# Hand-synchronised five-engine kernel for quantised cross-attention followed by a gated LoRA feed-forward: first full version

A Trainium2 kernel in raw Bass, reviewed for correctness before it was run.

## The reference

~~~python
import numpy as np
import jax
import jax.numpy as jnp
def _softmax(x, axis=-1):
    return jax.nn.softmax(x, axis=axis)
def _gelu(x):
    return jax.nn.gelu(x, approximate=True)
def _silu(x):
    return jax.nn.silu(x)
def _sigmoid(x):
    return jax.nn.sigmoid(x)
def _layernorm(x, axis=-1, eps=1e-05):
    m = jnp.mean(x, axis=axis, keepdims=True)
    v = jnp.var(x, axis=axis, keepdims=True)
    return (x - m) / jnp.sqrt(v + eps)
def _scatter_add(tgt, idx, src, axis=0):
    return tgt.at[idx].add(src)
def _segment_sum(src, seg, n):
    return jax.ops.segment_sum(src, seg, n)
kernel_name = 'mk_xattn_ffn_d1_seqx_r4_6b7252'
def setup_inputs(seed: int=0):
    np.random.seed(seed)
    _w = jnp.asarray
    def _rec_inputs():
        import jax
        import jax.numpy as jnp
        _rk = jax.random.key(seed)
        x = -0.000125 + 0.9999 * jax.random.normal(jax.random.fold_in(_rk, 1), (2, 512, 1024), jnp.float32)
        _lenS = 512 - jax.random.randint(jax.random.fold_in(_rk, 7), (2,), 0, max(1, 512 // 4) + 1, jnp.int32)
        _lenS2 = 1024 - jax.random.randint(jax.random.fold_in(_rk, 8), (2,), 0, max(1, 1024 // 4) + 1, jnp.int32)
        _ctx_4096P = jax.random.normal(jax.random.fold_in(_rk, 11), (2, 16, 1024), jnp.float32)
        _ctx_4096c = jax.random.dirichlet(jax.random.fold_in(_rk, 511), 0.3 * jnp.ones((16,), jnp.float32), (2, 1024))
        _ctx_4096t = jnp.einsum('bsk,bkd->bsd', _ctx_4096c, _ctx_4096P)
        _ctx_4096t = _ctx_4096t * jax.lax.rsqrt(jnp.mean(jnp.square(_ctx_4096t)) + 1e-12) * 0.953939
        ctx_4096 = -5.72187e-05 + 0.999849 * (_ctx_4096t + 0.3 * jax.random.normal(jax.random.fold_in(_rk, 611), (2, 1024, 1024), jnp.float32))
        return (x, ctx_4096)
    x, ctx_4096 = _rec_inputs()
    def _L0_xattn_setup():
        import jax, jax.numpy as jnp
        import numpy as np
        QMIN = 0.0
        QMAX = 255.0
        def fake_quant(x, scale, zp):
            s = scale.reshape(())
            z = zp.reshape(())
            q = jnp.clip(jnp.round(x / s + z), QMIN, QMAX)
            return (q - z) * s
        key = jax.random.key(seed)
        k1, k2 = jax.random.split(key)
        B, M, K, N = (4, 512, 1024, 1024)
        x1 = jax.random.normal(k1, (B, M, K), dtype=jnp.float32)
        x2 = jax.random.normal(k2, (B, K, N), dtype=jnp.float32)
        x1_scale = jnp.full((1,), 8.0 / 255.0, dtype=jnp.float32)
        x1_zp = jnp.full((1,), 128.0, dtype=jnp.float32)
        x2_scale = jnp.full((1,), 8.0 / 255.0, dtype=jnp.float32)
        x2_zp = jnp.full((1,), 128.0, dtype=jnp.float32)
        return {'x1': x1, 'x2': x2, 'x1_scale': x1_scale, 'x1_zp': x1_zp, 'x2_scale': x2_scale, 'x2_zp': x2_zp}
    _L0_xattn_all = _L0_xattn_setup()
    _L0_xattn_in = {k: v for k, v in _L0_xattn_all.items() if k in ('x1_scale', 'x1_zp', 'x2_scale', 'x2_zp')}
    del _L0_xattn_all
    def _L0_ffn_setup():
        import jax, jax.numpy as jnp
        import numpy as np
        B, S, D_IN, D_OUT = (2, 512, 1024, 1024)
        E, K, R = (8, 2, 16)
        SCALING = 32.0 / 16.0
        key = jax.random.key(seed)
        ks = jax.random.split(key, 6)
        x = jax.random.normal(ks[0], (B, S, D_IN), dtype=jnp.float32)
        gate_w = jax.random.normal(ks[1], (E, D_IN), dtype=jnp.float32) * 0.02
        base_w = jax.random.normal(ks[2], (D_OUT, D_IN), dtype=jnp.float32) * 0.02
        base_b = jax.random.normal(ks[3], (D_OUT,), dtype=jnp.float32) * 0.02
        lora_A = jax.random.normal(ks[4], (E, R, D_IN), dtype=jnp.float32) * 0.02
        lora_B = jax.random.normal(ks[5], (E, D_OUT, R), dtype=jnp.float32) * 0.02
        return {'x': x, 'gate_w': gate_w, 'base_w': base_w, 'base_b': base_b, 'lora_A': lora_A, 'lora_B': lora_B}
    _L0_ffn_all = _L0_ffn_setup()
    _L0_ffn_in = {k: v for k, v in _L0_ffn_all.items() if k in ('gate_w', 'base_w', 'base_b', 'lora_A', 'lora_B')}
    del _L0_ffn_all
    return {'x': x, 'ctx_4096': ctx_4096, 'L0_xattn_x1_scale': _L0_xattn_in['x1_scale'], 'L0_xattn_x1_zp': _L0_xattn_in['x1_zp'], 'L0_xattn_x2_scale': _L0_xattn_in['x2_scale'], 'L0_xattn_x2_zp': _L0_xattn_in['x2_zp'], 'L0_ffn_gate_w': _L0_ffn_in['gate_w'], 'L0_ffn_base_w': _L0_ffn_in['base_w'], 'L0_ffn_base_b': _L0_ffn_in['base_b'], 'L0_ffn_lora_A': _L0_ffn_in['lora_A'], 'L0_ffn_lora_B': _L0_ffn_in['lora_B']}
def reference(x, ctx_4096, L0_xattn_x1_scale, L0_xattn_x1_zp, L0_xattn_x2_scale, L0_xattn_x2_zp, L0_ffn_gate_w, L0_ffn_base_w, L0_ffn_base_b, L0_ffn_lora_A, L0_ffn_lora_B):
    import jax
    import jax.numpy as jnp
    def _L0_xattn_ref(x1, x2, x1_scale, x1_zp, x2_scale, x2_zp):
        import jax, jax.numpy as jnp
        import numpy as np
        QMIN = 0.0
        QMAX = 255.0
        def fake_quant(x, scale, zp):
            s = scale.reshape(())
            z = zp.reshape(())
            q = jnp.clip(jnp.round(x / s + z), QMIN, QMAX)
            return (q - z) * s
        q1 = fake_quant(x1, x1_scale, x1_zp)
        q2 = fake_quant(x2, x2_scale, x2_zp)
        return jnp.matmul(q1, q2)
    def _L0_ffn_ref(x, gate_w, base_w, base_b, lora_A, lora_B):
        import jax, jax.numpy as jnp
        import numpy as np
        B, S, D_IN, D_OUT = (2, 512, 1024, 1024)
        E, K, R = (8, 2, 16)
        SCALING = 32.0 / 16.0
        gate_logits = jnp.einsum('bsd,ed->bse', x, gate_w)
        weights, selected = jax.lax.top_k(gate_logits, K)
        weights = jax.nn.softmax(weights.astype(jnp.float32), axis=2).astype(x.dtype)
        result = jnp.einsum('bsd,od->bso', x, base_w) + base_b
        w_full = jnp.sum(jax.nn.one_hot(selected, E, dtype=x.dtype) * weights[..., None], axis=2)
        low = jnp.einsum('bsd,erd->ebsr', x, lora_A)
        lora_out = jnp.einsum('ebsr,eor,bse->bso', low, lora_B, w_full)
        result = result + SCALING * lora_out
        return result
    x = x + _L0_xattn_ref(_layernorm(x, axis=-1), ctx_4096, L0_xattn_x1_scale, L0_xattn_x1_zp, L0_xattn_x2_scale, L0_xattn_x2_zp)
    x = x + _L0_ffn_ref(_layernorm(x, axis=-1), L0_ffn_gate_w, L0_ffn_base_w, L0_ffn_base_b, L0_ffn_lora_A, L0_ffn_lora_B)
    return x
_drawn_inputs = setup_inputs
def setup_inputs(seed=0):
    import zlib
    import numpy as np
    out = dict(_drawn_inputs(seed))
    spreads = {}
    factors = {'L0_ffn_gate_w': 8.0, 'L0_ffn_base_b': 64.0, 'L0_ffn_lora_A': 8.0, 'L0_ffn_lora_B': 8.0}
    for name, (base, spread) in spreads.items():
        noise = np.random.default_rng([zlib.crc32(name.encode()), seed]).standard_normal(out[name].shape)
        drawn = base * np.exp(spread * noise) if base else spread * noise
        out[name] = jnp.asarray(drawn.astype(out[name].dtype))
    for name, factor in factors.items():
        out[name] = (out[name] * factor).astype(out[name].dtype)
    return out
~~~

## The kernel

A first version; none has passed the check yet.

The kernel fuses layernorm, 8-bit fake quantisation, the integer-valued bf16 attention matmul, a second layernorm and the top-2 LoRA feed-forward into one program with hand-placed semaphores. Zero points other than 128 are handled by column-sum and row-sum corrections, and the row part is added after the second layernorm because that norm ignores it. The fp32 projections run as three float32r products of high and low halves. Context, weight and LoRA loads stream through a five-slot ring, and each engine's work is interleaved by hand so that the two batches overlap.

~~~python
from contextlib import ExitStack
import concourse.bass as bass
from concourse import mybir
F32 = mybir.dt.float32
F32R = mybir.dt.float32r
BF16 = mybir.dt.bfloat16
U32 = mybir.dt.uint32
ALU = mybir.AluOpType
ACT = mybir.ActivationFunctionType
P = 128
HALF = 512
QMAX = 255.0
CENTRE = 128.0
ROUND = 1.5 * 2.0 ** 23
EPS = 1e-5
SCALING = 2.0
RING = 5
def xattn_ffn(nc, x, ctx, scales, w_t, ag_t, b_t, base_b, out):
    NB, S, D = x.shape
    S2 = ctx.shape[1]
    TILES = NB * S // P
    TPB = S // P
    KT = D // P
    CT = S2 // P
    AG = ag_t.shape[1] // KT
    ER = b_t.shape[0]
    E = AG - ER
    R = ER // E
    assert ER == P and D == 2 * HALF and CT == KT
    x_d = x.rearrange("b (t p) d -> (b t) p d", p=P)
    out_d = out.rearrange("b (t p) d -> (b t) p d", p=P)
    ctx_d = ctx.rearrange("b (k p) d -> (b k) p d", p=P)
    w_d = w_t.rearrange("(k p) o -> k p o", p=P)
    with ExitStack() as stack:
        def sb(name, shape, dt):
            return stack.enter_context(nc.sbuf_tensor(name, shape, dt))
        def psum(name, shape, dt=F32):
            return stack.enter_context(nc.psum_tensor(name, shape, dt))
        def sem(name):
            return stack.enter_context(nc.semaphore(name))
        x_sb = sb("x_sb", [P, TILES, D], F32)
        ring = sb("ring", [P, RING, KT * AG], F32)
        c2 = sb("c2", [P, CT, D], BF16)
        w_hi = sb("w_hi", [P, KT, D], F32R)
        w_lo = sb("w_lo", [P, KT, D], F32R)
        ag_hi = sb("ag_hi", [P, KT, AG], F32R)
        ag_lo = sb("ag_lo", [P, KT, AG], F32R)
        b_hi = sb("b_hi", [P, D], F32R)
        b_lo = sb("b_lo", [P, D], F32R)
        y = sb("y", [P, D], F32)
        yt_hi = sb("yt_hi", [P, 2, KT, P], F32R)
        yt_lo = sb("yt_lo", [P, 2, KT, P], F32R)
        xq = sb("xq", [P, 2, D], F32)
        c1 = sb("c1", [P, 2, D], BF16)
        c1t = sb("c1t", [P, 4, KT, P], BF16)
        zfix = sb("zfix", [P, D], F32)
        bias = sb("bias", [P, D], F32)
        csum = sb("csum", [P, D], F32R)
        ident_f = sb("ident_f", [P, P], F32)
        ident_b = sb("ident_b", [P, P], BF16)
        ones_b = sb("ones_b", [P, P], BF16)
        ones_r = sb("ones_r", [P, P], F32R)
        iota = sb("iota", [P, E], F32)
        low_w = sb("low_w", [P, ER], F32)
        lt_hi = sb("lt_hi", [P, P], F32R)
        lt_lo = sb("lt_lo", [P, P], F32R)
        q_in = sb("q_in", [P, 4], F32)
        q_rec = sb("q_rec", [P, 4], F32)
        q_d = sb("q_d", [P, 4], F32)
        q_ss = sb("q_ss", [P, 4], F32)
        stats = sb("stats", [P, 2, 6], F32)
        mv = sb("mv", [P, 2, TILES, 2], F32)
        ve = sb("ve", [P, 2, TILES], F32)
        ln_v = sb("ln_v", [P, 2, TILES], F32)
        r0 = sb("r0", [P, 2, TILES], F32)
        r_n = sb("r_n", [P, 2, TILES], F32)
        r_h = sb("r_h", [P, 2, TILES], F32)
        rstd = sb("rstd", [P, 2, TILES], F32)
        rowsum = sb("rowsum", [P, TILES], F32)
        rowfix = sb("rowfix", [P, TILES], F32)
        lg = sb("lg", [P, E], F32)
        top = sb("top", [P, 8], F32)
        top_i = sb("top_i", [P, 8], U32)
        top_f = sb("top_f", [P, 2], F32)
        ex = sb("ex", [P, 1], F32)
        den = sb("den", [P, 1], F32)
        wts = sb("wts", [P, 2], F32)
        hot = sb("hot", [P, 3, E], F32)
        ps_even = [psum(f"ps_even{h}", [P, HALF]) for h in range(2)]
        ps_odd = [psum(f"ps_odd{h}", [P, HALF]) for h in range(2)]
        ps_att = [psum(f"ps_att{h}", [P, HALF]) for h in range(2)]
        ps_t = psum("ps_t", [P, HALF])
        ps_g = psum("ps_g", [P, HALF])
        ffn_bank = [ps_even, ps_odd]
        def att_bank(t):
            return ps_odd if t < TPB and t % 2 else ps_att
        ps_tb = ps_t[:, :].bitcast(BF16)
        low_t = ps_g[:, 256:256 + P]
        x_in = [sem(f"x_in{t}") for t in range(TILES)]
        ring_in = [sem(f"ring_in{r}") for r in range(RING)]
        q_loaded = sem("q_loaded")
        bias_in = sem("bias_in")
        stored = sem("stored")
        consts = sem("consts")
        q_ready = sem("q_ready")
        dve_step = sem("dve_step")
        pool_step = sem("pool_step")
        var_ready = [sem(f"var_ready{i}") for i in range(2)]
        logv_ready = [sem(f"logv_ready{i}") for i in range(2)]
        r0_ready = [sem(f"r0_ready{i}") for i in range(2)]
        xn_ready = sem("xn_ready")
        xrelu_ready = sem("xrelu_ready")
        xround_ready = sem("xround_ready")
        c1_ready = sem("c1_ready")
        c1t_psum = sem("c1t_psum")
        c1t_ready = sem("c1t_ready")
        crelu_ready = sem("crelu_ready")
        cround_ready = sem("cround_ready")
        c2_ready = sem("c2_ready")
        csum_ready = sem("csum_ready")
        colsum_psum = sem("colsum_psum")
        zfix_ready = sem("zfix_ready")
        att_done = sem("att_done")
        att_taken = sem("att_taken")
        x1_ready = sem("x1_ready")
        y_ready = sem("y_ready")
        xb_ready = sem("xb_ready")
        yt_psum = sem("yt_psum")
        yhi_ready = sem("yhi_ready")
        ylo_ready = sem("ylo_ready")
        ag_hi_ready = sem("ag_hi_ready")
        ag_ready = sem("ag_ready")
        whi_ready = sem("whi_ready")
        wlo_ready = sem("wlo_ready")
        bhi_ready = sem("bhi_ready")
        blo_ready = sem("blo_ready")
        ag_done = sem("ag_done")
        top_ready = sem("top_ready")
        ex_ready = sem("ex_ready")
        loww_ready = sem("loww_ready")
        lowt_psum = sem("lowt_psum")
        lthi_ready = sem("lthi_ready")
        ltlo_ready = sem("ltlo_ready")
        ffn_done = sem("ffn_done")
        rowfix_ready = sem("rowfix_ready")
        out_ready = sem("out_ready")
        ss, ssd1, ssd2, ssdd = (q_ss[:, i:i + 1] for i in range(4))
        loads = [("c", k) for k in range(CT)] + [("a", 0)] + [("w", k) for k in range(KT)] + [("b", 0)] \
            + [("c", CT + k) for k in range(CT)]
        at = {key: i for i, key in enumerate(loads)}
        def slot(key):
            return ring[:, at[key] % RING, 0:(KT * AG if key[0] == "a" else D)]
        def arrived(eng, key):
            eng.wait_ge(ring_in[at[key] % RING], 16 * (at[key] // RING + 1))
        block = stack.enter_context(nc.Block())
        @block.sync
        def _(sp):
            for i, s in enumerate(scales):
                sp.dma_start(q_in[:, i:i + 1], s.rearrange("(a b) -> a b", a=1).broadcast_to([P, 1])).then_inc(q_loaded, 16)
            def load_x(t):
                sp.dma_start(x_sb[:, t, :], x_d[t]).then_inc(x_in[t], 16)
            def load_ring(key):
                i = at[key]
                if i >= RING:
                    kind, k = loads[i - RING]
                    if kind == "c":
                        sp.wait_ge(c2_ready, k + 1)
                    elif kind == "w":
                        sp.wait_ge(wlo_ready, k + 1)
                    elif kind == "a":
                        sp.wait_ge(ag_ready, 1)
                    else:
                        sp.wait_ge(blo_ready, 1)
                kind, k = key
                src = ctx_d[k] if kind == "c" else w_d[k] if kind == "w" else ag_t if kind == "a" else b_t
                sp.dma_start(slot(key), src).then_inc(ring_in[i % RING], 16)
            load_x(0)
            load_x(1)
            for k in range(CT):
                load_ring(("c", k))
                if k == 3:
                    load_x(2)
                if k == 5:
                    load_x(3)
            load_ring(("a", 0))
            for k in range(KT):
                load_ring(("w", k))
            load_ring(("b", 0))
            sp.dma_start(bias[:, :], base_b.rearrange("(a d) -> a d", a=1).broadcast_to([P, D])).then_inc(bias_in, 16)
            for t in range(TPB, TILES):
                load_x(t)
            for k in range(CT):
                load_ring(("c", CT + k))
            for t in range(TILES):
                for h in range(2):
                    cols = slice(h * HALF, (h + 1) * HALF)
                    sp.wait_ge(out_ready, 2 * t + h + 1)
                    sp.dma_start(out_d[t][:, cols], x_sb[:, t, cols]).then_inc(stored, 16)
            sp.wait_ge(stored, 32 * TILES)
        @block.gpsimd
        def _(pool):
            steps = [0]
            def chain(ins):
                steps[0] += 1
                ins.then_inc(pool_step, 1)
                pool.wait_ge(pool_step, steps[0])
            chain(pool.memset(ident_f[:, :], 0.0))
            pool.affine_select(out=ident_f[:, :], in_=ident_f[:, :], compare_op=ALU.not_equal, fill=1.0, base=0,
                               pattern=[[-1, P]], channel_multiplier=1).then_inc(consts, 1)
            pool.wait_ge(consts, 1)
            pool.tensor_copy(ident_b[:, :], ident_f[:, :]).then_inc(consts, 1)
            pool.memset(ones_b[:, :], 1.0).then_inc(consts, 1)
            pool.memset(ones_r[:, :].bitcast(F32), 1.0).then_inc(consts, 1)
            for e in range(E):
                pool.memset(iota[:, e:e + 1], float(e)).then_inc(consts, 1)
            def finish_context(k):
                pool.wait_ge(cround_ready, k + 1)
                if k >= CT:
                    pool.wait_ge(att_done, TPB)
                pool.tensor_scalar(c2[:, k % CT, :], slot(("c", k)), -(ROUND + CENTRE), 1.0,
                                   ALU.add, ALU.mult).then_inc(c2_ready, 1)
            def sum_context():
                pool.wait_ge(c2_ready, 2 * CT)
                for k in range(1, CT):
                    a = c2[:, 0, :] if k == 1 else csum[:, :].bitcast(F32)
                    ins = pool.tensor_tensor(csum[:, :], a, c2[:, k, :], ALU.add)
                    if k < CT - 1:
                        chain(ins)
                ins.then_inc(csum_ready, 1)
            def add_zfix(t):
                pool.wait_ge(att_taken, 2 * t + 2)
                pool.wait_ge(zfix_ready, 2 * (t // TPB) + 2)
                pool.tensor_tensor(x_sb[:, t, :], x_sb[:, t, :], zfix[:, :], ALU.add).then_inc(x1_ready, 1)
            def add_bias(t):
                if t == 0:
                    pool.wait_ge(bias_in, 16)
                pool.wait_ge(y_ready, t + 1)
                pool.tensor_tensor(x_sb[:, t, :], x_sb[:, t, :], bias[:, :], ALU.add).then_inc(xb_ready, 1)
            for k in range(CT):
                finish_context(k)
            for t in range(TPB):
                add_zfix(t)
            add_bias(0)
            add_bias(1)
            for k in range(CT):
                finish_context(CT + k)
            sum_context()
            add_bias(2)
            add_bias(3)
            for t in range(TPB, TILES):
                add_zfix(t)
                add_bias(t)
        @block.scalar
        def _(act):
            def first_guess(ln, t):
                act.wait_ge(var_ready[ln], t + 1)
                act.activation(ln_v[:, ln, t:t + 1], ve[:, ln, t:t + 1], ACT.Ln).then_inc(logv_ready[ln], 1)
                act.wait_ge(logv_ready[ln], t + 1)
                act.activation(r0[:, ln, t:t + 1], ln_v[:, ln, t:t + 1], ACT.Exp,
                               scale=-0.5).then_inc(r0_ready[ln], 1)
            def relu_x(t):
                act.wait_ge(q_ready, 1)
                act.wait_ge(xn_ready, t + 1)
                act.activation(xq[:, t % 2, :], xq[:, t % 2, :], ACT.Relu, bias=q_in[:, 1:2],
                               scale=q_rec[:, 0:1]).then_inc(xrelu_ready, 1)
            def integers_x(t):
                act.wait_ge(xround_ready, t + 1)
                if t >= 2:
                    act.wait_ge(c1t_psum, t - 1)
                act.activation(c1[:, t % 2, :], xq[:, t % 2, :], ACT.Copy, bias=-(ROUND + CENTRE),
                               accum_out=rowsum[:, t:t + 1]).then_inc(c1_ready, 1)
                act.wait_ge(c1_ready, t + 1)
                act.mul(rowfix[:, t:t + 1], rowsum[:, t:t + 1], ssd2).then_inc(rowfix_ready, 1)
            def take_c1t(t):
                act.wait_ge(c1t_psum, t + 1)
                if t >= 4:
                    act.wait_ge(att_done, t - 3)
                act.activation(c1t[:, t % 4].rearrange("p k m -> p (k m)"), ps_tb, ACT.Copy).then_inc(c1t_ready, 1)
            def relu_context(k):
                act.wait_ge(q_ready, 1)
                arrived(act, ("c", k))
                act.activation(slot(("c", k)), slot(("c", k)), ACT.Relu, bias=q_in[:, 3:4],
                               scale=q_rec[:, 2:3]).then_inc(crelu_ready, 1)
            def zero_point_columns(b):
                act.wait_ge(colsum_psum, b + 1)
                if b == 1:
                    act.wait_ge(x1_ready, TPB)
                for h in range(2):
                    bank = ps_even[h] if b == 0 else ps_att[h]
                    act.activation(zfix[:, h * HALF:(h + 1) * HALF], bank[:, :], ACT.Identity, bias=ssdd,
                                   scale=ssd1).then_inc(zfix_ready, 1)
            def split_w_hi(k):
                arrived(act, ("w", k))
                act.activation(w_hi[:, k, :], slot(("w", k)), ACT.Copy).then_inc(whi_ready, 1)
            def split_b_hi():
                arrived(act, ("b", 0))
                act.activation(b_hi[:, :], slot(("b", 0)), ACT.Copy).then_inc(bhi_ready, 1)
            def split_ag_hi():
                arrived(act, ("a", 0))
                act.activation(ag_hi[:, :, :].rearrange("p k n -> p (k n)"), slot(("a", 0)), ACT.Copy).then_inc(ag_hi_ready, 1)
            def split_y_hi(t, g):
                act.wait_ge(yt_psum, 2 * t + g + 1)
                if t >= 2:
                    act.wait_ge(ffn_done, t - 1)
                act.activation(yt_hi[:, t % 2, 4 * g:4 * g + 4, :].rearrange("p k m -> p (k m)"), ps_t[:, :],
                               ACT.Copy).then_inc(yhi_ready, 1)
            def exp_gate(t):
                act.wait_ge(top_ready, t + 1)
                act.activation(ex[:, :], top[:, 0:1], ACT.Exp, bias=top[:, 1:2], scale=-1.0).then_inc(ex_ready, 1)
            def split_low_hi(t):
                act.wait_ge(lowt_psum, t + 1)
                if t >= 1:
                    act.wait_ge(ffn_done, t)
                act.activation(lt_hi[:, :], low_t, ACT.Copy).then_inc(lthi_ready, 1)
            first_guess(0, 0)
            relu_x(0)
            first_guess(0, 1)
            relu_x(1)
            integers_x(0)
            take_c1t(0)
            relu_context(0)
            integers_x(1)
            take_c1t(1)
            for k in range(1, 6):
                relu_context(k)
            first_guess(0, 2)
            relu_x(2)
            relu_context(6)
            integers_x(2)
            take_c1t(2)
            relu_context(7)
            first_guess(0, 3)
            relu_x(3)
            integers_x(3)
            take_c1t(3)
            zero_point_columns(0)
            split_ag_hi()
            split_w_hi(0)
            first_guess(1, 0)
            split_w_hi(1)
            split_y_hi(0, 0)
            split_y_hi(0, 1)
            for k in range(2, KT):
                split_w_hi(k)
            split_b_hi()
            exp_gate(0)
            first_guess(1, 1)
            split_low_hi(0)
            split_y_hi(1, 0)
            split_y_hi(1, 1)
            for k in range(CT):
                relu_context(CT + k)
            exp_gate(1)
            first_guess(1, 2)
            split_low_hi(1)
            split_y_hi(2, 0)
            split_y_hi(2, 1)
            first_guess(0, 4)
            relu_x(4)
            integers_x(4)
            take_c1t(4)
            zero_point_columns(1)
            for t in range(2, TILES):
                exp_gate(t)
                split_low_hi(t)
                if t + 3 < TILES:
                    first_guess(0, t + 3)
                    relu_x(t + 3)
                    integers_x(t + 3)
                    take_c1t(t + 3)
                if t + 1 < TILES:
                    first_guess(1, t + 1)
                    split_y_hi(t + 1, 0)
                    split_y_hi(t + 1, 1)
        @block.vector
        def _(dve):
            steps = [0]
            def chain(ins):
                steps[0] += 1
                ins.then_inc(dve_step, 1)
                dve.wait_ge(dve_step, steps[0])
            def quant_constants():
                dve.wait_ge(q_loaded, 64)
                dve.reciprocal(q_rec[:, :], q_in[:, :]).then_inc(q_ready, 1)
                chain(dve.tensor_scalar(q_d[:, :], q_in[:, :], -1.0, CENTRE, ALU.mult, ALU.add))
                chain(dve.tensor_tensor(ss, q_in[:, 0:1], q_in[:, 2:3], ALU.mult))
                chain(dve.tensor_tensor(ssd1, ss, q_d[:, 1:2], ALU.mult))
                chain(dve.tensor_tensor(ssd2, ss, q_d[:, 3:4], ALU.mult))
                dve.tensor_scalar(ssdd, ssd1, q_d[:, 3:4], float(S2), ALU.mult, ALU.mult).then_inc(q_ready, 1)
            def variance(ln, t):
                if ln == 0:
                    dve.wait_ge(x_in[t], 16)
                else:
                    dve.wait_ge(x1_ready, t + 1)
                for h in range(2):
                    ins = dve.bn_stats(stats[:, h, :], x_sb[:, t, h * HALF:(h + 1) * HALF])
                    chain(ins)
                chain(dve.bn_aggr(mv[:, ln, t, :], stats[:, :, :].rearrange("p a b -> p (a b)")))
                dve.tensor_scalar(ve[:, ln, t:t + 1], mv[:, ln, t, 1:2], EPS, None, ALU.add).then_inc(var_ready[ln], 1)
            def sharpen(ln, t):
                v, r = ve[:, ln, t:t + 1], r0[:, ln, t:t + 1]
                dve.wait_ge(r0_ready[ln], t + 1)
                chain(dve.scalar_tensor_tensor(out=r_n[:, ln, t:t + 1], in0=r, scalar=r, in1=v,
                                               op0=ALU.mult, op1=ALU.mult))
                chain(dve.tensor_scalar(r_h[:, ln, t:t + 1], r_n[:, ln, t:t + 1], -0.5, 1.5, ALU.mult, ALU.add))
                chain(dve.tensor_tensor(rstd[:, ln, t:t + 1], r_h[:, ln, t:t + 1], r, ALU.mult))
            def normalise_x(t):
                sharpen(0, t)
                if t >= 2:
                    dve.wait_ge(c1_ready, t - 1)
                dve.tensor_scalar(xq[:, t % 2, :], x_sb[:, t, :], mv[:, 0, t, 0:1], rstd[:, 0, t:t + 1],
                                  ALU.subtract, ALU.mult).then_inc(xn_ready, 1)
            def round_x(t):
                dve.wait_ge(xrelu_ready, t + 1)
                dve.tensor_scalar(xq[:, t % 2, :], xq[:, t % 2, :], QMAX, ROUND, ALU.min,
                                  ALU.add).then_inc(xround_ready, 1)
            def round_context(k):
                dve.wait_ge(crelu_ready, k + 1)
                dve.tensor_scalar(slot(("c", k)), slot(("c", k)), QMAX, ROUND, ALU.min,
                                  ALU.add).then_inc(cround_ready, 1)
            def add_attention(t):
                dve.wait_ge(att_done, t + 1)
                if t == 0:
                    dve.wait_ge(q_ready, 2)
                for h in range(2):
                    cols = slice(h * HALF, (h + 1) * HALF)
                    ins = dve.scalar_tensor_tensor(out=x_sb[:, t, cols], in0=att_bank(t)[h][:, :], scalar=ss,
                                                   in1=x_sb[:, t, cols], op0=ALU.mult, op1=ALU.add)
                    ins.then_inc(att_taken, 1)
            def normalise_x1(t):
                sharpen(1, t)
                if t >= 1:
                    dve.wait_ge(yt_psum, 2 * t)
                dve.tensor_scalar(y[:, :], x_sb[:, t, :], mv[:, 1, t, 0:1], rstd[:, 1, t:t + 1],
                                  ALU.subtract, ALU.mult).then_inc(y_ready, 1)
            def split_y_lo(t, g):
                dve.wait_ge(yhi_ready, 2 * t + g + 1)
                ks = slice(4 * g, 4 * g + 4)
                dve.tensor_tensor(yt_lo[:, t % 2, ks, :].rearrange("p k m -> p (k m)"), ps_t[:, :],
                                  yt_hi[:, t % 2, ks, :].rearrange("p k m -> p (k m)").bitcast(F32),
                                  ALU.subtract).then_inc(ylo_ready, 1)
            def split_w_lo(k):
                dve.wait_ge(whi_ready, k + 1)
                dve.tensor_tensor(w_lo[:, k, :], slot(("w", k)), w_hi[:, k, :].bitcast(F32),
                                  ALU.subtract).then_inc(wlo_ready, 1)
            def split_ag_lo():
                dve.wait_ge(ag_hi_ready, 1)
                dve.tensor_tensor(ag_lo[:, :, :].rearrange("p k n -> p (k n)"), slot(("a", 0)),
                                  ag_hi[:, :, :].rearrange("p k n -> p (k n)").bitcast(F32),
                                  ALU.subtract).then_inc(ag_ready, 1)
            def split_b_lo():
                dve.wait_ge(bhi_ready, 1)
                dve.tensor_tensor(b_lo[:, :], slot(("b", 0)), b_hi[:, :].bitcast(F32),
                                  ALU.subtract).then_inc(blo_ready, 1)
            def top_logits(t):
                dve.wait_ge(ag_done, t + 1)
                chain(dve.tensor_copy(lg[:, :], ps_g[:, ER:AG]))
                dve.max(top[:, :], lg[:, :]).then_inc(top_ready, 1)
                dve.wait_ge(top_ready, t + 1)
                chain(dve.max_index(top_i[:, :], top[:, :], lg[:, :]))
                chain(dve.tensor_copy(top_f[:, :], top_i[:, 0:2]))
            def weigh_low(t):
                dve.wait_ge(ex_ready, t + 1)
                chain(dve.tensor_scalar(den[:, :], ex[:, :], 1.0, 1.0 / SCALING, ALU.add, ALU.mult))
                chain(dve.reciprocal(wts[:, 0:1], den[:, :]))
                chain(dve.tensor_tensor(wts[:, 1:2], wts[:, 0:1], ex[:, :], ALU.mult))
                for i in range(2):
                    chain(dve.tensor_scalar(hot[:, i, :], iota[:, :], top_f[:, i:i + 1], wts[:, i:i + 1],
                                            ALU.is_equal, ALU.mult))
                chain(dve.tensor_tensor(hot[:, 2, :], hot[:, 0, :], hot[:, 1, :], ALU.add))
                if t >= 1:
                    dve.wait_ge(lowt_psum, t)
                dve.tensor_tensor(low_w[:, :].rearrange("p (e r) -> p e r", e=E),
                                  ps_g[:, 0:ER].rearrange("p (e r) -> p e r", e=E),
                                  hot[:, 2, :].unsqueeze(2).broadcast_to([P, E, R]), ALU.mult).then_inc(loww_ready, 1)
            def split_low_lo(t):
                dve.wait_ge(lthi_ready, t + 1)
                dve.tensor_tensor(lt_lo[:, :], low_t, lt_hi[:, :].bitcast(F32), ALU.subtract).then_inc(ltlo_ready, 1)
            def finish_tile(t):
                dve.wait_ge(ffn_done, t + 1)
                dve.wait_ge(xb_ready, t + 1)
                dve.wait_ge(rowfix_ready, t + 1)
                for h in range(2):
                    cols = slice(h * HALF, (h + 1) * HALF)
                    dve.scalar_tensor_tensor(out=x_sb[:, t, cols], in0=ffn_bank[t % 2][h][:, :],
                                             scalar=rowfix[:, t:t + 1], in1=x_sb[:, t, cols],
                                             op0=ALU.add, op1=ALU.add).then_inc(out_ready, 1)
            quant_constants()
            variance(0, 0)
            normalise_x(0)
            variance(0, 1)
            round_x(0)
            normalise_x(1)
            round_x(1)
            for k in range(4):
                round_context(k)
            variance(0, 2)
            round_context(4)
            round_context(5)
            normalise_x(2)
            variance(0, 3)
            round_x(2)
            round_context(6)
            normalise_x(3)
            round_context(7)
            round_x(3)
            add_attention(0)
            add_attention(1)
            split_ag_lo()
            variance(1, 0)
            split_w_lo(0)
            normalise_x1(0)
            add_attention(2)
            split_w_lo(1)
            split_y_lo(0, 0)
            split_y_lo(0, 1)
            split_w_lo(2)
            add_attention(3)
            for k in range(3, KT):
                split_w_lo(k)
            split_b_lo()
            top_logits(0)
            variance(1, 1)
            weigh_low(0)
            normalise_x1(1)
            split_low_lo(0)
            split_y_lo(1, 0)
            split_y_lo(1, 1)
            finish_tile(0)
            for k in range(CT):
                round_context(CT + k)
            top_logits(1)
            variance(1, 2)
            weigh_low(1)
            normalise_x1(2)
            split_low_lo(1)
            split_y_lo(2, 0)
            split_y_lo(2, 1)
            variance(0, 4)
            normalise_x(4)
            round_x(4)
            finish_tile(1)
            for t in range(2, TILES):
                if t + 2 < TILES:
                    add_attention(t + 2)
                if t + 3 < TILES:
                    variance(0, t + 3)
                top_logits(t)
                weigh_low(t)
                split_low_lo(t)
                if t + 3 < TILES:
                    normalise_x(t + 3)
                    round_x(t + 3)
                if t + 1 < TILES:
                    variance(1, t + 1)
                    normalise_x1(t + 1)
                    split_y_lo(t + 1, 0)
                    split_y_lo(t + 1, 1)
                finish_tile(t)
        @block.tensor
        def _(pe):
            t_bank_free = [None]
            def wait_t_bank():
                if t_bank_free[0] is not None:
                    pe.wait_ge(*t_bank_free[0])
            def transpose_c1(t):
                wait_t_bank()
                pe.wait_ge(c1_ready, t + 1)
                for k in range(KT):
                    ins = pe.transpose(ps_tb[:, k * P:(k + 1) * P], c1[:, t % 2, k * P:(k + 1) * P], ident_b[:, :])
                ins.then_inc(c1t_psum, 1)
                t_bank_free[0] = (c1t_ready, t + 1)
            def transpose_y(t, g):
                wait_t_bank()
                pe.wait_ge(y_ready, t + 1)
                for k in range(4 * g, 4 * g + 4):
                    ins = pe.transpose(ps_t[:, (k % 4) * P:(k % 4 + 1) * P], y[:, k * P:(k + 1) * P], ident_f[:, :])
                ins.then_inc(yt_psum, 1)
                t_bank_free[0] = (ylo_ready, 2 * t + g + 1)
            def attention(t, k):
                pe.wait_ge(c2_ready, CT * (t // TPB) + k + 1)
                if k == 0:
                    pe.wait_ge(c1t_ready, t + 1)
                    if 2 <= t < TPB:
                        pe.wait_ge(att_taken, 2 * t - 2)
                    if t == TPB:
                        pe.wait_ge(zfix_ready, 4)
                    if t > TPB:
                        pe.wait_ge(att_taken, 2 * t)
                for h in range(2):
                    ins = pe.matmul(att_bank(t)[h][:, :], c1t[:, t % 4, k, :], c2[:, k, h * HALF:(h + 1) * HALF],
                                    start=(k == 0), stop=(k == CT - 1))
                if k == CT - 1:
                    ins.then_inc(att_done, 1)
            def column_sums(b):
                if b == 1:
                    pe.wait_ge(csum_ready, 1)
                    pe.wait_ge(att_taken, 2 * TPB)
                    for h in range(2):
                        ins = pe.matmul(ps_att[h][:, :], ones_r[:, :], csum[:, h * HALF:(h + 1) * HALF],
                                        start=True, stop=True)
                    ins.then_inc(colsum_psum, 1)
            def column_sums_of(k):
                for h in range(2):
                    ins = pe.matmul(ps_even[h][:, :], ones_b[:, :], c2[:, k, h * HALF:(h + 1) * HALF],
                                    start=(k == 0), stop=(k == CT - 1))
                if k == CT - 1:
                    ins.then_inc(colsum_psum, 1)
            def low_and_gate(t):
                pe.wait_ge(ylo_ready, 2 * t + 2)
                if t == 0:
                    pe.wait_ge(ag_ready, 1)
                else:
                    pe.wait_ge(ltlo_ready, t)
                for k in range(KT):
                    h, l = yt_hi[:, t % 2, k, :], yt_lo[:, t % 2, k, :]
                    pe.matmul(ps_g[:, 0:AG], h, ag_hi[:, k, :], start=(k == 0), stop=False)
                    pe.matmul(ps_g[:, 0:AG], h, ag_lo[:, k, :], start=False, stop=False)
                    ins = pe.matmul(ps_g[:, 0:AG], l, ag_hi[:, k, :], start=False, stop=(k == KT - 1))
                ins.then_inc(ag_done, 1)
            def base(t, k):
                if t == 0:
                    pe.wait_ge(wlo_ready, k + 1)
                if k == 0:
                    if t == 0:
                        pe.wait_ge(zfix_ready, 2)
                    elif t == 1:
                        pe.wait_ge(att_taken, 2 * TPB)
                    else:
                        pe.wait_ge(out_ready, 2 * (t - 1))
                for a, b in ((yt_hi, w_hi), (yt_hi, w_lo), (yt_lo, w_hi)):
                    for h in range(2):
                        pe.matmul(ffn_bank[t % 2][h][:, :], a[:, t % 2, k, :], b[:, k, h * HALF:(h + 1) * HALF],
                                  start=(k == 0 and a is yt_hi and b is w_hi), stop=False)
            def transpose_low(t):
                pe.wait_ge(loww_ready, t + 1)
                pe.transpose(low_t, low_w[:, :], ident_f[:, :]).then_inc(lowt_psum, 1)
            def lora(t):
                pe.wait_ge(ltlo_ready, t + 1)
                if t == 0:
                    pe.wait_ge(blo_ready, 1)
                for h in range(2):
                    cols = slice(h * HALF, (h + 1) * HALF)
                    bank = ffn_bank[t % 2][h][:, :]
                    pe.matmul(bank, lt_hi[:, :], b_hi[:, cols], start=False, stop=False)
                    pe.matmul(bank, lt_hi[:, :], b_lo[:, cols], start=False, stop=False)
                    ins = pe.matmul(bank, lt_lo[:, :], b_hi[:, cols], start=False, stop=True)
                ins.then_inc(ffn_done, 1)
            pe.wait_ge(consts, 4)
            transpose_c1(0)
            transpose_c1(1)
            for k in range(CT):
                attention(0, k)
                attention(1, k)
                column_sums_of(k)
            transpose_c1(2)
            for k in range(CT):
                attention(2, k)
            transpose_c1(3)
            for k in range(CT):
                attention(3, k)
            transpose_y(0, 0)
            transpose_y(0, 1)
            for t in range(TILES):
                low_and_gate(t)
                for k in range(KT):
                    base(t, k)
                    if t + 1 < TILES and k == 3:
                        transpose_y(t + 1, 0)
                    if t + 1 < TILES and k == 5:
                        transpose_y(t + 1, 1)
                    if k == 4:
                        transpose_low(t)
                    if k == 6 and 1 <= t <= TPB:
                        transpose_c1(t + TPB - 1)
                    if k == 6 and t == 1:
                        column_sums(1)
                lora(t)
                if 1 <= t <= TPB:
                    for k in range(CT):
                        attention(t + TPB - 1, k)
_SCALES = ("L0_xattn_x1_scale", "L0_xattn_x1_zp", "L0_xattn_x2_scale", "L0_xattn_x2_zp")
def kernel(**inputs):
    import numpy as _np
    import concourse.bacc as _bacc
    from concourse import mybir as _mybir
    from concourse.bass_utils import run_bass_kernel_spmd as _run
    x = _np.ascontiguousarray(inputs["x"])
    d = x.shape[-1]
    gate_w = _np.asarray(inputs["L0_ffn_gate_w"])
    lora_a = _np.asarray(inputs["L0_ffn_lora_A"]).reshape(-1, d)
    lora_b = _np.asarray(inputs["L0_ffn_lora_B"])
    ag = _np.concatenate([lora_a, gate_w]).T.reshape(d // P, P, -1).transpose(1, 0, 2).reshape(P, -1)
    laid = {"in_x": x, "in_ctx": inputs["ctx_4096"]}
    for name in _SCALES:
        laid["in_" + name] = inputs[name]
    laid["in_w_t"] = _np.asarray(inputs["L0_ffn_base_w"]).T
    laid["in_ag_t"] = ag
    laid["in_b_t"] = lora_b.transpose(0, 2, 1).reshape(-1, lora_b.shape[1])
    laid["in_base_b"] = inputs["L0_ffn_base_b"]
    laid = {name: _np.ascontiguousarray(a) for name, a in laid.items()}
    nc = _bacc.Bacc("TRN2", target_bir_lowering=False, num_devices=1)
    aps = {name: nc.dram_tensor(name, a.shape, _mybir.dt.from_np(a.dtype), kind="ExternalInput").ap()
           for name, a in laid.items()}
    out = nc.dram_tensor("out_x", x.shape, _mybir.dt.float32, kind="ExternalOutput").ap()
    xattn_ffn(nc, aps["in_x"], aps["in_ctx"], [aps["in_" + n] for n in _SCALES], aps["in_w_t"], aps["in_ag_t"],
              aps["in_b_t"], aps["in_base_b"], out)
    r = _run(nc, [laid], core_ids=[0])
    return r.results[0]["out_x"]
~~~

## The check

The check is the build for the chip, then a run in the instruction-level simulator with its race detector on. The run must end, and the outputs must be finite and agree with the reference within bounds. The ways it can end:

A. it passes
B. a data race: two accesses to the same memory (SBUF, PSUM or DRAM) that nothing orders, a PSUM bank conflict among them
C. a semaphore race: a wait that different increments can meet, or an increment or clear that is not ordered with a wait and can change what the wait sees
D. deadlock or hang: instructions wait on each other for ever, whether the build finds the cycle, the simulator stops, or the run times out
E. NaN or inf turns up in an output or on the way
F. wrong values: finite, but they differ from the reference by more than the check allows
G. a read of memory that was never written or still holds another tile's data, or an access out of bounds
H. the build refuses the kernel: no space, an operand or instruction that the hardware rules do not allow, or a check of the builder such as low-precision accumulation
I. the chip stops the program with an error

## The review, before the run

**Capacity.** The SBUF tensors add up to about 206 KiB per partition against roughly 208 usable. Eight one-bank PSUM tensors fill PSUM exactly, and there are about 65 semaphores. All of it fits.

**Engine order against semaphore waits (highest risk).** Each engine runs its list in order, so every hand-placed wait must be met by work that does not sit behind it.

The opening closes. `first_guess(0,0)`, `normalise_x(0)`, `relu_x(0)`, `round_x(0)`, `integers_x(0)`, `transpose_c1(0)` and `take_c1t(0)` hand over cleanly. Tile 1 does the same.

Context tiles 0 to 6 also flow. `c5` to `c7` wait for `c2_ready` 1 to 3, which tiles 0 to 2 supply.

Tile 2 does not close. The scalar list reads `relu_context(6)`, `integers_x(2)`, `take_c1t(2)`, `relu_context(7)`.
- `take_c1t(2)` does `act.wait_ge(c1t_psum, t + 1)`, which needs 3.
- The third increment comes from `transpose_c1(2)`. The tensor engine issues that only after the loop of `attention(0, k)`, `attention(1, k)` and `column_sums_of(k)` over all eight k.
- `attention(0, 7)` does `pe.wait_ge(c2_ready, CT * (t // TPB) + k + 1)`, which needs 8.
- The eighth `c2_ready` is `finish_context(7)`, which waits for `cround_ready` 8, so for `round_context(7)`.
- `round_context(7)` waits for `crelu_ready` 8, so for `relu_context(7)`.
- `relu_context(7)` stands behind `take_c1t(2)` in the scalar list.

That is a closed cycle of ACT, PE, Pool, DVE and back to ACT. At the stall `c1t_psum` is 2, `crelu_ready` is 7 and `c2_ready` is 7.

DVE is held one step earlier still. `normalise_x(3)` precedes `round_context(7)` and needs `r0_ready[0]` at 4. That comes from `first_guess(0, 3)`, which is also behind `take_c1t(2)`. Moving only `relu_context(7)` ahead would therefore leave a second cycle through this edge.

No other increment reaches these semaphores, and no timing avoids the cycle. It is fixed by program order.

**Buffers checked and found ordered.**
- Ring slots: `load_ring` waits for the last consumer of `loads[i - RING]` (`c2_ready`, `ag_ready`, `wlo_ready` or `blo_ready`). `ring_in` has one DMA in flight per slot.
- `xq`: `c1_ready >= t - 1`. `c1`: `c1t_psum >= t - 1`. `c1t`: `att_done >= t - 3`. Each names the previous user.
- `c2` for batch 1 waits for `att_done` 4, which also covers the column-sum matmuls by PE order.
- `ps_t`: `wait_t_bank` waits for the last reader, and DVE reads it only after `yhi_ready`.
- `ps_g`: the next `low_and_gate` waits for `ltlo_ready >= t`.
- Attention and FFN banks: `att_taken` at 2t-2 or 2t, `zfix_ready` at 2 or 4, and `out_ready` at 2(t-1) all match.
- `x_sb` passes DVE, Pool, DVE, Pool, DVE, SP through `att_taken`, `x1_ready`, `y_ready`, `xb_ready` and `out_ready`.
- `iota` has no direct wait on DVE; Pool order before `x1_ready` covers it.
- `q_loaded` and `stored` are waited on only at their totals, 64 and 256.

**Numerics.** Clipping before rounding is equivalent because the bounds are integers. ROUND + 128 is exact in fp32, and the values in [-128, 127] are exact in bf16. Row constants cancel in the second layernorm. One Newton step on `exp(-0.5 ln v)` suffices. The hi/lo splits protect the top-2 choice.

**Build rules.** `ones_r` is filled through a `bitcast(F32)` view and then read as float32r, and Pool writes `csum` as float32r. A verifier could object to either, but nothing shown says it does.

**Least trusted place:** the scalar sequence around `take_c1t(2)` and `relu_context(7)`, against the tensor engine's position for `transpose_c1(2)`.

Chances: A 0.02, B 0.03, C 0.01, D 0.86, E 0.01, F 0.01, G 0.01, H 0.05, I 0.00.

Forecast: D

## The result

The version deadlocked.

~~~text
DeadlockException: Deadlock detected!
simulate(): machine quiescent with 22 timeline(s) still parked — deadlock:
  core 0 I-1300: parked on DeviceAcquire { device: Engine { engine: PE, component: WAIT_STAGE }, role: OTHER, parts: DeviceParts { mask: 65535, mode: 0 } }
  core 0 I-1300: parked on SemWait { wait: SyncWait { sync_type: semaphore, id: 134, ant_name: Some("c2_ready"), wait_mode: sem_ge_imm, wait_value: Some(8), wait_reg: None }, receive_overhead_ns: 29 }
  core 0 I-1301: parked on DeviceAcquire { device: Engine { engine: PE, component: WAIT_STAGE }, role: OTHER, parts: DeviceParts { mask: 65535, mode: 0 } }
  core 0 I-1303: parked on DeviceAcquire { device: Engine { engine: PE, component: WAIT_STAGE }, role: OTHER, parts: DeviceParts { mask: 65535, mode: 0 } }
  core 0 I-1304: parked on DeviceAcquire { device: Engine { engine: PE, component: WAIT_STAGE }, role: OTHER, parts: DeviceParts { mask: 65535, mode: 0 } }
  core 0 I-1305: parked on DeviceAcquire { device: Engine { engine: PE, component: WAIT_STAGE }, role: OTHER, parts: DeviceParts { mask: 65535, mode: 0 } }
  core 0 I-1306: parked on DeviceAcquire { device: Engine { engine: PE, component: WAIT_STAGE }, role: OTHER, parts: DeviceParts { mask: 65535, mode: 0 } }
  core 0 I-1308: parked on DeviceAcquire { device: Engine { engine: PE, component: WAIT_STAGE }, role: OTHER, parts: DeviceParts { mask: 65535, mode: 0 } }
  core 0 I-179: parked on SemWait { wait: SyncWait { sync_type: semaphore, id: 133, ant_name: Some("cround_ready"), wait_mode: sem_ge_imm, wait_value: Some(8), wait_reg: None }, receive_overhead_ns: 35 }
  core 0 I-181: parked on DeviceAcquire { device: Engine { engine: Pool, component: WAIT_STAGE }, role: OTHER, parts: DeviceParts { mask: 65535, mode: 0 } }
  core 0 I-321: parked on SemWait { wait: SyncWait { sync_type: semaphore, id: 130, ant_name: Some("c1t_psum"), wait_mode: sem_ge_imm, wait_value: Some(3), wait_reg: None }, receive_overhead_ns: 8 }
  core 0 I-323: parked on DeviceAcquire { device: Engine { engine: Activation, component: WAIT_STAGE }, role: OTHER, parts: DeviceParts { mask: 65535, mode: 0 } }
  core 0 I-656: parked on SemWait { wait: SyncWait { sync_type: semaphore, id: 124, ant_name: Some("r0_ready0"), wait_mode: sem_ge_imm, wait_value: Some(4), wait_reg: None }, receive_overhead_ns: 7 }
  core 0 I-658: parked on DeviceAcquire { device: Engine { engine: DVE, component: WAIT_STAGE }, role: OTHER, parts: DeviceParts { mask: 65535, mode: 0 } }
[cut]
~~~

## The repair

A later version passed the same check. Against the failing version:

~~~diff
--- before.py
+++ after.py
@@ -327,10 +327,10 @@
             relu_x(2)
             relu_context(6)
             integers_x(2)
-            take_c1t(2)
             relu_context(7)
             first_guess(0, 3)
             relu_x(3)
+            take_c1t(2)
             integers_x(3)
             take_c1t(3)
             zero_point_columns(0)
@@ -345,15 +345,15 @@
             split_b_hi()
             exp_gate(0)
             first_guess(1, 1)
+            split_y_hi(1, 0)
             split_low_hi(0)
-            split_y_hi(1, 0)
             split_y_hi(1, 1)
             for k in range(CT):
                 relu_context(CT + k)
             exp_gate(1)
             first_guess(1, 2)
+            split_y_hi(2, 0)
             split_low_hi(1)
-            split_y_hi(2, 0)
             split_y_hi(2, 1)
             first_guess(0, 4)
             relu_x(4)
@@ -362,16 +362,17 @@
             zero_point_columns(1)
             for t in range(2, TILES):
                 exp_gate(t)
+                if t + 1 < TILES:
+                    first_guess(1, t + 1)
+                    split_y_hi(t + 1, 0)
                 split_low_hi(t)
+                if t + 1 < TILES:
+                    split_y_hi(t + 1, 1)
                 if t + 3 < TILES:
                     first_guess(0, t + 3)
                     relu_x(t + 3)
                     integers_x(t + 3)
                     take_c1t(t + 3)
-                if t + 1 < TILES:
-                    first_guess(1, t + 1)
-                    split_y_hi(t + 1, 0)
-                    split_y_hi(t + 1, 1)
         @block.vector
         def _(dve):
             steps = [0]
@@ -523,8 +524,8 @@
             variance(1, 1)
             weigh_low(0)
             normalise_x1(1)
+            split_y_lo(1, 0)
             split_low_lo(0)
-            split_y_lo(1, 0)
             split_y_lo(1, 1)
             finish_tile(0)
             for k in range(CT):
@@ -533,8 +534,8 @@
             variance(1, 2)
             weigh_low(1)
             normalise_x1(2)
+            split_y_lo(2, 0)
             split_low_lo(1)
-            split_y_lo(2, 0)
             split_y_lo(2, 1)
             variance(0, 4)
             normalise_x(4)
@@ -543,19 +544,21 @@
             for t in range(2, TILES):
                 if t + 2 < TILES:
                     add_attention(t + 2)
+                if t + 1 < TILES:
+                    variance(1, t + 1)
+                top_logits(t)
                 if t + 3 < TILES:
                     variance(0, t + 3)
-                top_logits(t)
                 weigh_low(t)
+                if t + 1 < TILES:
+                    normalise_x1(t + 1)
+                    split_y_lo(t + 1, 0)
                 split_low_lo(t)
+                if t + 1 < TILES:
+                    split_y_lo(t + 1, 1)
                 if t + 3 < TILES:
                     normalise_x(t + 3)
                     round_x(t + 3)
-                if t + 1 < TILES:
-                    variance(1, t + 1)
-                    normalise_x1(t + 1)
-                    split_y_lo(t + 1, 0)
-                    split_y_lo(t + 1, 1)
                 finish_tile(t)
         @block.tensor
         def _(pe):
@@ -654,9 +657,9 @@
                 attention(1, k)
                 column_sums_of(k)
             transpose_c1(2)
+            transpose_c1(3)
             for k in range(CT):
                 attention(2, k)
-            transpose_c1(3)
             for k in range(CT):
                 attention(3, k)
             transpose_y(0, 0)
~~~

## Which parts matter

Each of these was run through the same check:

- the repair without its part at lines 371 to 527 (from `if t + 1 < TILES:`) of the failing version: failed with a data race ("RaceCondition: Single-core race (core 0) / READ(ln_v) without proper synchronization with prior op WRITE(ln_v) which is Activation instruction #89, but this READ is only synchronized with Activation instructions through #86. / Prior Instruction I-471 : ACT Activation wait:S[var_ready1]>=4 out=[dt.float32@ln_v_set+11:[[16, 128], [1, 1]]] in=[dt.float32@ve_set+11:[[16, 128], [1, 1]], 0, 1, 0] func=ActivationFunctionType.Ln  update:S[logv_ready1]++1")
- the repair without its part at lines 554 to 659 (from `if t + 1 < TILES:`) of the failing version: failed with a data race ("RaceCondition: Single-core race (core 0) / READ(x_sb) without proper synchronization with prior op WRITE(x_sb) which is Pool instruction #49, but this READ is only synchronized with Pool instructions through #47. / Prior Instruction I-238 :  PL TensorTensor wait:S[y_ready]>=4 out=[dt.float32@x_sb_set+3072:[[8192, 128], [1, 1024]]] in=[dt.float32@x_sb_set+3072:[[8192, 128], [1, 1024]], dt.float32@bias_set:[[1024, 128], [1, 1024]]] op=AluOpType.add  update:S[xb_ready]++1")
- only the part of the repair at lines 330 to 330 (from `take_c1t(2)`) of the failing version: deadlocked, as before
- only the part of the repair at lines 334 to 349 (from `integers_x(3)`) of the failing version: deadlocked, as before
- only the part of the repair at lines 355 to 366 (from `split_low_hi(1)`) of the failing version: deadlocked, as before
- only the part of the repair at lines 371 to 527 (from `if t + 1 < TILES:`) of the failing version: deadlocked, as before

## Why

The fault is hand-placed program order on four in-order engines. Two groups of cycles are present, and the tool met the first.

**First cycle (shown by the run).**
- ACT: `take_c1t(2)` stands before `relu_context(7)` and `first_guess(0, 3)`.
- PE: the loop holding `attention(0, k)` stands before `transpose_c1(2)`.
- DVE: `normalise_x(3)` stands before `round_context(7)`.

The waits then close:
- `take_c1t(2)` needs `c1t_psum` at t + 1 = 3, which `transpose_c1(2)` gives.
- PE stops earlier, at `attention(0, 7)`, which needs `c2_ready` at 8.
- That increment is Pool's `finish_context(7)`, which needs `cround_ready` at 8, so `round_context(7)`.
- DVE stops at `normalise_x(3)`, which needs `r0_ready[0]` at 4 from `first_guess(0, 3)`. That stands behind `take_c1t(2)`.
- Past that, `round_context(7)` would need `crelu_ready` at 8 from `relu_context(7)`, which also stands behind `take_c1t(2)`.

The semaphore waits in the printed part of the report, which is cut, are these four: `c2_ready` 8, `cround_ready` 8, `c1t_psum` 3 and `r0_ready0` 4.

**Second group (from the code; the failing run never reached it).** Take loop trip t = 2.
- PE: `transpose_y(3, 0)` at k = 3 stands before `transpose_low(2)` at k = 4.
- DVE: `split_low_lo(2)` stands before `normalise_x1(3)`.
- ACT: `split_low_hi(2)` stands before `first_guess(1, 3)`.

PE waits for `y_ready` 4 from `normalise_x1(3)`. DVE waits at `split_low_lo(2)` for `lthi_ready` 3, and ACT at `split_low_hi(2)` for `lowt_psum` 3, which the blocked PE would give.

A further cycle is on ACT. `take_c1t(5)` stands before `split_y_hi(3, 0)`. It needs `transpose_c1(5)` at k = 6, behind `transpose_y(3, 1)` at k = 5. That transpose waits through `wait_t_bank` for `ylo_ready` 7, which needs `split_y_hi(3, 0)`.

**The repair.** Moving `take_c1t(2)` below `relu_context(7)` and `first_guess(0, 3)` breaks the first cycle. Placing it after `relu_x(3)` as well is not required.

In the loops, four moves break the second group:
- `first_guess(1, t + 1)` ahead of `split_low_hi(t)`.
- `variance(1, t + 1)` and `normalise_x1(t + 1)` ahead of `split_low_lo(t)`.
- The `split_y_hi` calls ahead of `take_c1t(t + 3)`.
- `split_y_lo(t + 1, 0)` ahead of `normalise_x(t + 3)`. The repair also puts `split_y_hi(t + 1, 1)` ahead of `first_guess(0, t + 3)`, which `normalise_x(t + 3)` waits for, and `transpose_y(t + 1, 1)` waits for that `split_y_lo`; the old DVE order would close a new cycle.

These are cures: the order no longer closes on itself.

By reading, the rest is scheduling. That covers the swaps of `split_y_hi`/`split_low_hi` and `split_y_lo`/`split_low_lo` for tiles 0 to 2, `top_logits(t)` ahead of `variance(0, t + 3)`, and `transpose_c1(3)` ahead of `attention(2, k)`. The straight-line code for tiles 0 and 1 already runs `normalise_x1` and `first_guess(1, ...)` before the low split.

**The part runs.** They cut moves in half.
- Line 330 alone deletes `take_c1t(2)`, so `c1t_ready` is one short for `attention(2, 0)`.
- Lines 334 to 349 alone add a second call and leave the first in place.
- The other two parts run alone leave the first cycle untouched.
- Without lines 371 to 527, ACT keeps both copies of its block. `ln_v_set+11` is LN 1, tile 3 (8 + 3), and the second Ln's `logv_ready` wait is already met.
- Without lines 554 to 659, DVE repeats `variance(1, 3)` against `add_bias(3)` (`x_sb_set+3072` is tile 3).

Both races come from the duplicates. They are not faults of the failing version.

**Not settled.** The `take_c1t(2)` move alone was not run, so the second group rests on the code. Which loop moves are strictly necessary was also not run.

## On a chip

The kernel would hang on a chip too, most likely ending in an execution timeout. The Trainium skill's "Debugging Trainium Hangs" names unsatisfiable semaphore waits as a cause, and its PSUM page gives ACT, DVE and Pool strict FIFO queues and has matmuls start and complete in program order. No chip run is shown.

## The review in hindsight

The verdict and the cause were right. The deciding step was placing "`relu_context(7)` stands behind `take_c1t(2)` in the scalar list" against PE's position for `transpose_c1(2)`. The review also found that DVE stops first at `normalise_x(3)` for `r0_ready[0]` at 4, and the tool's output shows exactly that wait. Its warning that moving only `relu_context(7)` leaves a cycle holds by the code.

The real flaw is coverage. It stated the rule "every hand-placed wait must be met by work that does not sit behind it" for each engine, but applied it only as far as this first stall. The later entries, such as "`ps_t`: `wait_t_bank` waits for the last reader", establish exclusion and say nothing of progress.

Comparing PE's k == 3 `transpose_y(t + 1, 0)` and k == 4 `transpose_low(t)` with DVE's `split_low_lo(t)` before `normalise_x1(t + 1)` would have shown a second cycle in the steady loop. A reader repairing only the place named would, by the code, have met another deadlock (not run).

## What to carry to other kernels

In a kernel with hand-placed semaphores and per-engine instruction lists, check each wait by finding its producer in the other engine's list and asking what stands before that producer, until the chain ends or closes. Do this for the prologue and again for the steady loop, because a deadlock report shows the stall that was reached, not the cycles that lie behind it. A wait that correctly protects a buffer says nothing about whether its producer can ever run. When a call is moved, move it whole: the half-applied moves tested above ended in a deadlock or in a race that a duplicated call caused.
